# A change to a kernel

A Trainium2 kernel in raw Bass for eight cores. Each change is traced through the code before it is run; then its result is given, and at the end why.

## The inputs

From the reference program:

~~~python
kernel_name = 'mk_conv_preact_d2_conv_nhwc192_fe9032'
_drawn_inputs = setup_inputs
def setup_inputs(seed: int = 0):
    np.random.seed(seed)
    _w = jnp.asarray
    def _rec_inputs():
        import jax
        import jax.numpy as jnp
        _gk = jax.random.key(seed)
        x = -0.0003482 + 1 * jax.random.normal(jax.random.fold_in(_gk, 1), (4, 128, 192, 192), jnp.float32)
        return x
    x = _rec_inputs()
    def _L0_conv_setup():
        import jax, jax.numpy as jnp
        import numpy as np
        K_SIZE = 7
        key = jax.random.key(seed)
        k0, k1, k2, k3 = jax.random.split(key, 4)
        B, C, H, W = (4, 128, 192, 192)
        O, K = (128, K_SIZE)
        x = jax.random.normal(k0, (B, C, H, W), dtype=jnp.float32)
        offsets = jax.random.normal(k1, (B, K, H, W), dtype=jnp.float32) * 0.5
        tumor_center = jax.random.uniform(k2, (B, 2), dtype=jnp.float32) * H
        kernel_w = jax.random.normal(k3, (O * K, C), dtype=jnp.float32) / np.sqrt(C)
        kernel_b = jnp.zeros((O * K,), dtype=jnp.float32)
        return {'x': x, 'offsets': offsets, 'tumor_center': tumor_center, 'kernel_w': kernel_w, 'kernel_b': kernel_b}
    _L0_conv_all = _L0_conv_setup()
    _L0_conv_in = {k: v for k, v in _L0_conv_all.items() if k in ('offsets', 'tumor_center', 'kernel_w', 'kernel_b', )}
    del _L0_conv_all
    def _L1_conv_setup():
        import jax, jax.numpy as jnp
        import numpy as np
        K_SIZE = 7
        key = jax.random.key(seed)
        k0, k1, k2, k3 = jax.random.split(key, 4)
        B, C, H, W = (4, 128, 192, 192)
        O, K = (128, K_SIZE)
        x = jax.random.normal(k0, (B, C, H, W), dtype=jnp.float32)
        offsets = jax.random.normal(k1, (B, K, H, W), dtype=jnp.float32) * 0.5
        tumor_center = jax.random.uniform(k2, (B, 2), dtype=jnp.float32) * H
        kernel_w = jax.random.normal(k3, (O * K, C), dtype=jnp.float32) / np.sqrt(C)
        kernel_b = jnp.zeros((O * K,), dtype=jnp.float32)
        return {'x': x, 'offsets': offsets, 'tumor_center': tumor_center, 'kernel_w': kernel_w, 'kernel_b': kernel_b}
    _L1_conv_all = _L1_conv_setup()
    _L1_conv_in = {k: v for k, v in _L1_conv_all.items() if k in ('offsets', 'tumor_center', 'kernel_w', 'kernel_b', )}
    del _L1_conv_all
    return {
        "x": x,
        "L0_conv_offsets": _L0_conv_in["offsets"],
        "L0_conv_tumor_center": _L0_conv_in["tumor_center"],
        "L0_conv_kernel_w": _L0_conv_in["kernel_w"],
        "L0_conv_kernel_b": _L0_conv_in["kernel_b"],
        "L1_conv_offsets": _L1_conv_in["offsets"],
        "L1_conv_tumor_center": _L1_conv_in["tumor_center"],
        "L1_conv_kernel_w": _L1_conv_in["kernel_w"],
        "L1_conv_kernel_b": _L1_conv_in["kernel_b"],
    }
def setup_inputs(seed=0):
    import zlib
    import numpy as np
    out = dict(_drawn_inputs(seed))
    spreads = {'L0_conv_kernel_b': (0.0, 0.1), 'L1_conv_kernel_b': (0.0, 0.1)}
    factors = {}
    for name, (base, spread) in spreads.items():
        noise = np.random.default_rng([zlib.crc32(name.encode()), seed]).standard_normal(out[name].shape)
        drawn = base * np.exp(spread * noise) if base else spread * noise
        out[name] = jnp.asarray(drawn.astype(out[name].dtype))
    for name, factor in factors.items():
        out[name] = (out[name] * factor).astype(out[name].dtype)
    return out
~~~

## The kernel

This version passes the check below.

~~~python
from contextlib import ExitStack
import concourse.bass as bass
from concourse import mybir
F32 = mybir.dt.float32
F32R = mybir.dt.float32r
BF16 = mybir.dt.bfloat16
ALU = mybir.AluOpType
ACT = mybir.ActivationFunctionType
AX = mybir.AxisListType
CORES = 8
C = 128
TAPS = 7
ALL_GROUPS = 32
EPS = 1e-5
LAYERS = 2
ORDER = '00000011001100110011100110011111'
BATCHES = (((0,), ()), ((1,), ()), ((2, 3), ()), ((4, 5), (0, 1)), ((6, 7), (2, 3)), ((8, 9), (4, 5)), ((10, 11), (6, 7)), ((12, 13), (8, 9)), ((14, 15), (10, 11)), ((), (12, 13)), ((), (14, 15)))
HI0_SLOTS = (-1, -1, -1, 0, 0, 1, 4, 5, 8, 9, 13, 13, 15, 17, 18, 19)
SQUARE0_SLOTS = (-1, -1, 0, 0, 1, 1, 3, 4, 6, 6, 10, 12, 14, 17, 18, 20)
SQUARE1_SLOTS = (2, 2, 3, 5, 7, 9, 11, 12, 14, 16, 21, 21, 25, 25, 27, 28)
HI1_ON_ACT = (15,)
HI1_AHEAD = 2
HI_RING = (6, 4)
LO_RING = 4
S_RING = 2
SPREAD = (0.6, 0.95)
W1_AFTER = 3
EARLY = 2
WARM_UP = (6, 0, 2)
W1_SLOT = 1
SUM1_SLOT = 0
S_BANKS = 3
Z_BANKS = 2
UNITS = 2
STEPS = ("variance", "guarded variance", "inverse", "bias of s", "mean W 1", "correction", "std", "beta")
WINDOW = 7
GAPS = 4
class Plan:
    def __init__(self, groups):
        self.jobs = [(int(layer), ORDER[:p].count(layer)) for p, layer in enumerate(ORDER)]
        assert sorted(self.jobs) == [(layer, g) for layer in range(LAYERS) for g in range(groups)]
        self.slot = {job: p for p, job in enumerate(self.jobs)}
        self.chain_of, self.column, self.chains, columns = {}, {}, [], 0
        for n, batch in enumerate(BATCHES):
            batch_jobs = [(layer, g) for layer in range(LAYERS) for g in batch[layer]]
            for job in batch_jobs:
                self.chain_of[job], self.column[job] = n, columns
                columns += 1
            first = min(self.slot[job] for job in batch_jobs)
            fed = max(max(HI0_SLOTS[g], SQUARE0_SLOTS[g]) if layer == 0 else SQUARE1_SLOTS[g]
                      for layer, g in batch_jobs)
            fed = max(fed, first - 1 - WINDOW)
            if n > 1:
                fed = max(fed, self.chains[-1][2][-1] // GAPS)
            start, gaps = GAPS * (fed + 1), GAPS * (first - fed - 1)
            assert n == 0 or fed < first - 1, (n, fed, first)
            share = SPREAD[gaps > GAPS] * gaps / len(STEPS)
            self.chains.append((fed, first, [start + int(share * i) for i in range(len(STEPS))]))
        self.columns = columns
        self.act = {p: [] for p in range(-1, len(self.jobs))}
        for p, work in self.act.items():
            work += [("hi", 1, g) for g in HI1_ON_ACT if self.slot[1, g] == p + HI1_AHEAD]
            work += [("hi", 0, g) for g in range(groups) if HI0_SLOTS[g] == p]
            work += [("square", 0, g) for g in range(groups) if g > 0 and SQUARE0_SLOTS[g] == p]
            work += [("square", 1, g) for g in range(groups) if SQUARE1_SLOTS[g] == p]
        self.mean_squares = {p: [n for n, chain in enumerate(self.chains) if n > 0 and chain[0] + 1 == p]
                             for p in range(len(self.jobs))}
        self.roots = {(p, i): [] for p in range(len(self.jobs)) for i in range(2)}
        for n, (_, first, gaps) in enumerate(self.chains):
            if n > 0:
                p = gaps[STEPS.index("guarded variance")] // GAPS
                self.roots[(p + 1, 0) if p + 1 < first else (p, 1)].append(n)
    def count(self, kind, layer, g):
        done = 0
        for p in sorted(self.act):
            for k, l, i in self.act[p]:
                done += k == kind
                if (k, l, i) == (kind, layer, g):
                    return done
        raise KeyError((kind, layer, g))
def build(nc, x, w0, b0, w1, b1, out):
    GROUPS, _, N = x.shape
    COUNT = C * N
    S_COLS = N // S_BANKS
    UNIT = N // UNITS
    Z_COLS = UNIT // Z_BANKS
    plan = Plan(GROUPS)
    jobs, slot, chains = plan.jobs, plan.slot, plan.chains
    assert UNITS == 2 and max(S_COLS, Z_COLS) <= 512 and S_COLS * S_BANKS == Z_COLS * Z_BANKS * UNITS == N
    ctx = ExitStack()
    with ctx:
        def sb(name, shape, dt=F32):
            return ctx.enter_context(nc.sbuf_tensor(name, shape, dt))
        def sem(name):
            return ctx.enter_context(nc.semaphore(name))
        x_sb = sb("x_sb", [C, GROUPS, N])
        x_hi = [sb(f"x_hi{l}", [C, HI_RING[l], N], F32R) for l in range(LAYERS)]
        x_lo = sb("x_lo", [C, LO_RING, N], F32R)
        s_sb = sb("s_sb", [C, S_RING, N])
        act_junk = sb("act_junk", [C, 2, N], BF16)
        dve_junk = sb("dve_junk", [C, N], BF16)
        x_sums = sb("x_sums", [C, 2, GROUPS])
        y_sum = sb("y_sum", [C, UNITS, GROUPS])
        x1_squares = sb("x1_squares", [C, GROUPS])
        squared_mean = sb("squared_mean", [C, plan.columns])
        mean_w = sb("mean_w", [C, plan.columns])
        var = sb("var", [C, plan.columns])
        squared_root = sb("squared_root", [C, plan.columns])
        root = sb("root", [C, plan.columns])
        inv_var = sb("inv_var", [C, plan.columns])
        s_bias = sb("s_bias", [C, plan.columns])
        beta = sb("beta", [C, plan.columns])
        w_in = sb("w_in", [C, LAYERS, TAPS * C])
        b_in = sb("b_in", [C, LAYERS, TAPS])
        w_sum = sb("w_sum", [C, LAYERS, C])
        w_row = sb("w_row", [C, LAYERS])
        b_sum = sb("b_sum", [C, LAYERS])
        wt1 = sb("wt1", [C, C])
        wt_hi = sb("wt_hi", [C, LAYERS, C], F32R)
        wt_lo = sb("wt_lo", [C, LAYERS, C], F32R)
        ones = sb("ones", [C, 512], F32R)
        averaging = sb("averaging", [C, C])
        ident = sb("ident", [C, C])
        s_ps = ctx.enter_context(nc.psum_tensor("s_ps", [C, S_BANKS, 512], F32))
        z_ps = ctx.enter_context(nc.psum_tensor("z_ps", [C, UNITS, Z_BANKS, 512], F32))
        stat_ps = ctx.enter_context(nc.psum_tensor("stat_ps", [C, 512], F32))
        turned = (z_ps[:, 0, 0, 0:C], s_ps[:, S_BANKS - 1, S_COLS:S_COLS + C])
        correction = sb("correction", [C, plan.columns])
        std = sb("std", [C, plan.columns])
        raw_var = sb("raw_var", [C, plan.columns])
        x_loaded = [sem(f"x_loaded{g}") for g in range(GROUPS)]
        w_loaded = [sem(f"w_loaded{l}") for l in range(LAYERS)]
        stored = sem("stored")
        ident_ready = sem("ident_ready")
        consts_ready = sem("consts_ready")
        w_summed = [sem(f"w_summed{l}") for l in range(LAYERS)]
        w_turned = sem("w_turned")
        w_hi_ready = sem("w_hi_ready")
        w_ready = sem("w_ready")
        hi_ready = sem("hi_ready")
        hi1_ready = sem("hi1_ready")
        first_lo_ready = sem("first_lo_ready")
        lo_ready = sem("lo_ready")
        squared = sem("squared")
        first_squared = sem("first_squared")
        sums_ready = sem("sums_ready")
        s_ready = sem("s_ready")
        prod_ready = sem("prod_ready")
        y_ready = sem("y_ready")
        added = sem("added")
        stat_ready = sem("stat_ready")
        step_done = sem("step_done")
        mean_squared = sem("mean_squared")
        root_ready = sem("root_ready")
        def wait(e, s, value):
            if value > 0:
                e.wait_ge(s, value)
        def wait_step(e, n, name):
            e.wait_ge(step_done, len(STEPS) * n + STEPS.index(name) + 1)
        def span(n, layer=None):
            first = sum(len(groups) for batch in BATCHES[:n] for groups in batch)
            k0, k1 = (len(groups) for groups in BATCHES[n])
            at, end = {None: (0, k0 + k1), 0: (0, k0), 1: (k0, k0 + k1)}[layer]
            return slice(first + at, first + end), slice(at, end)
        def hi_of(layer, g):
            return x_hi[layer][:, g % HI_RING[layer]]
        def wait_hi(e, layer, g):
            if layer == 1 and g not in HI1_ON_ACT:
                e.wait_ge(hi1_ready, g + 1 - sum(i < g for i in HI1_ON_ACT))
            else:
                e.wait_ge(hi_ready, plan.count("hi", layer, g))
        def wait_hi_free(e, layer, g):
            if g >= HI_RING[layer]:
                e.wait_ge(prod_ready, UNITS * (slot[layer, g - HI_RING[layer]] + 1))
        def unit_of(tile, a):
            return tile[:, UNIT * a:UNIT * (a + 1)].rearrange("p (k n) -> p k n", k=Z_BANKS)
        block = ctx.enter_context(nc.Block())
        @block.sync
        def _(sp):
            for g in range(GROUPS):
                sp.dma_start(x_sb[:, g], x[g]).then_inc(x_loaded[g], 16)
                if g == W1_AFTER:
                    sp.dma_start(w_in[:, 1], w1.rearrange("(o k) c -> o (k c)", k=TAPS)).then_inc(w_loaded[1], 16)
                    sp.dma_start(b_in[:, 1], b1.rearrange("(o k) -> o k", k=TAPS)).then_inc(w_loaded[1], 16)
            for g in range(GROUPS - 1):
                sp.wait_ge(added, UNITS * (slot[1, g] + 1))
                sp.dma_start(out[g], x_sb[:, g]).then_inc(stored, 16)
            last = GROUPS - 1
            for a in range(UNITS):
                part = slice(UNIT * a, UNIT * (a + 1))
                sp.wait_ge(added, UNITS * slot[1, last] + a + 1)
                sp.dma_start(out[last][:, part], x_sb[:, last, part]).then_inc(stored, 16)
            sp.wait_ge(stored, 16 * (GROUPS + UNITS - 1))
        @block.scalar
        def _(act):
            def weights_hi(l):
                nc.scalar.activation(wt_hi[:, l], turned[l], ACT.Copy).then_inc(w_hi_ready, 1)
            def split_hi(layer, g):
                wait_hi_free(act, layer, g)
                if layer == 0:
                    act.wait_ge(x_loaded[g], 16)
                    nc.scalar.activation(hi_of(0, g), x_sb[:, g], ACT.Copy,
                                         accum_out=x_sums[:, 0, g:g + 1]).then_inc(hi_ready, 1)
                else:
                    act.wait_ge(added, UNITS * (slot[0, g] + 1))
                    nc.scalar.activation(hi_of(1, g), x_sb[:, g], ACT.Copy).then_inc(hi_ready, 1)
            def square(layer, g):
                n = plan.count("square", layer, g)
                if layer == 0:
                    act.wait_ge(x_loaded[g], 16)
                else:
                    act.wait_ge(added, UNITS * (slot[0, g] + 1))
                wait(act, squared, n - 2)
                to = x_sums[:, 1, g:g + 1] if layer == 0 else x1_squares[:, g:g + 1]
                nc.scalar.activation(act_junk[:, n % 2], x_sb[:, g], ACT.Square,
                                     accum_out=to).then_inc(squared, 1)
            def square_mean(n):
                of, at = span(n)
                act.wait_ge(stat_ready, n + 1)
                nc.scalar.activation(squared_mean[:, of], stat_ps[:, at], ACT.Square).then_inc(mean_squared, 1)
            def take_root(n):
                of, _ = span(n)
                wait_step(act, n, "guarded variance")
                nc.scalar.activation(root[:, of], var[:, of], ACT.Sqrt).then_inc(root_ready, 1)
                act.wait_ge(root_ready, 2 * n + 1)
                nc.scalar.activation(squared_root[:, of], root[:, of], ACT.Square).then_inc(root_ready, 1)
            def scale_sums(p):
                layer, g = jobs[p]
                column = plan.column[layer, g]
                wait_step(act, plan.chain_of[layer, g], "bias of s")
                act.wait_ge(sums_ready, p + 1)
                wait(act, y_ready, UNITS * (p + 1 - S_RING))
                nc.scalar.activation(s_sb[:, p % S_RING].rearrange("p (k n) -> p k n", k=S_BANKS),
                                     s_ps[:, :, 0:S_COLS], ACT.Identity, scale=inv_var[:, column:column + 1],
                                     bias=s_bias[:, column:column + 1]).then_inc(s_ready, 1)
            act.dma_start(w_in[:, 0], w0.rearrange("(o k) c -> o (k c)", k=TAPS)).then_inc(w_loaded[0], 16)
            act.dma_start(b_in[:, 0], b0.rearrange("(o k) -> o k", k=TAPS)).then_inc(w_loaded[0], 16)
            nc.scalar.preload_act_table(ACT.Sqrt)
            early = plan.act[-1]
            for kind, layer, g in early[:EARLY]:
                if kind == "hi":
                    split_hi(layer, g)
                else:
                    square(layer, g)
            act.wait_ge(w_turned, 1)
            weights_hi(0)
            for kind, layer, g in early[EARLY:]:
                if kind == "hi":
                    split_hi(layer, g)
                else:
                    square(layer, g)
            square_mean(0)
            take_root(0)
            for p in range(len(jobs)):
                if p == W1_SLOT:
                    act.wait_ge(sums_ready, p + 1)
                    nc.scalar.activation(wt1[:], turned[1], ACT.Copy).then_inc(w_hi_ready, 1)
                    weights_hi(1)
                scale_sums(p)
                for n in plan.mean_squares[p]:
                    square_mean(n)
                for n in plan.roots[p, 0]:
                    take_root(n)
                for kind, layer, g in plan.act[p]:
                    if kind == "hi":
                        split_hi(layer, g)
                    else:
                        square(layer, g)
                for n in plan.roots[p, 1]:
                    take_root(n)
        @block.gpsimd
        def _(pool):
            nc.gpsimd.memset(ident[:], 0.0).then_inc(ident_ready, 1)
            pool.wait_ge(ident_ready, 1)
            nc.gpsimd.affine_select(out=ident[:], in_=ident[:], compare_op=ALU.not_equal, fill=1.0, base=0,
                                    pattern=[[-1, C]], channel_multiplier=1).then_inc(ident_ready, 1)
            for p, (layer, g) in enumerate(jobs):
                ahead = p + 1
                if ahead < len(jobs) and jobs[ahead][0] == 1 and jobs[ahead][1] not in HI1_ON_ACT:
                    nxt = jobs[ahead][1]
                    pool.wait_ge(added, UNITS * (slot[0, nxt] + 1))
                    wait_hi_free(pool, 1, nxt)
                    nc.gpsimd.tensor_scalar(hi_of(1, nxt), x_sb[:, nxt], 1.0, 0.0, ALU.mult,
                                            ALU.add).then_inc(hi1_ready, 1)
                if p == W1_SLOT + 1:
                    pool.wait_ge(w_hi_ready, LAYERS + 1)
                    nc.gpsimd.tensor_tensor(wt_lo[:, 1], wt1[:], wt_hi[:, 1].bitcast(F32),
                                            ALU.subtract).then_inc(w_ready, 1)
                if p == 0:
                    continue
                wait_hi(pool, layer, g)
                wait(pool, prod_ready, UNITS * (p + 1 - LO_RING))
                nc.gpsimd.tensor_tensor(x_lo[:, p % LO_RING], x_sb[:, g], hi_of(layer, g).bitcast(F32),
                                        ALU.subtract).then_inc(lo_ready, 1)
        @block.tensor
        def _(pe):
            def turn_weights(l):
                pe.wait_ge(w_summed[l], 1)
                nc.tensor.transpose(turned[l], w_sum[:, l], ident[:]).then_inc(w_turned, 1)
            def add_channels(n):
                wait(pe, step_done, len(STEPS) * n)
                k = sum(len(groups) for groups in BATCHES[n])
                (_, at0), (_, at1) = span(n, 0), span(n, 1)
                mean_and_sq = stat_ps[:, 0:2 * k].rearrange("p (j g) -> p j g", j=2)
                for layer, groups in enumerate(BATCHES[n]):
                    for g in groups:
                        if (layer, g) == (0, 0):
                            pe.wait_ge(first_squared, 1)
                        else:
                            pe.wait_ge(squared, plan.count("square", layer, g))
                    if groups and layer == 0:
                        of = slice(groups[0], groups[-1] + 1)
                        pe.wait_ge(hi_ready, plan.count("hi", 0, groups[-1]))
                        mm = nc.tensor.matmul(mean_and_sq[:, :, at0], averaging[:], x_sums[:, :, of], start=True,
                                              stop=True)
                    if groups and layer == 1:
                        of = slice(groups[0], groups[-1] + 1)
                        pe.wait_ge(y_ready, UNITS * (slot[0, groups[-1]] + 1))
                        sums = (x_sums[:, 0, of], y_sum[:, 0, of], y_sum[:, 1, of])
                        for i, part in enumerate(sums):
                            nc.tensor.matmul(mean_and_sq[:, 0, at1], averaging[:], part, start=i == 0,
                                             stop=i == len(sums) - 1)
                        mm = nc.tensor.matmul(mean_and_sq[:, 1, at1], averaging[:], x1_squares[:, of], start=True,
                                              stop=True)
                mm.then_inc(stat_ready, 1)
            def channel_sums(p):
                layer, g = jobs[p]
                if p == 0:
                    pe.wait_ge(first_lo_ready, 1)
                else:
                    pe.wait_ge(lo_ready, p)
                wait_hi(pe, layer, g)
                wait(pe, s_ready, p)
                if p == W1_SLOT:
                    turn_weights(1)
                for part, tile in enumerate((hi_of(layer, g), x_lo[:, p % LO_RING])):
                    for k in range(S_BANKS):
                        mm = nc.tensor.matmul(s_ps[:, k, 0:S_COLS], ones[:, 0:C], tile[:, S_COLS * k:S_COLS * (k + 1)],
                                              start=part == 0, stop=part == 1)
                mm.then_inc(sums_ready, 1)
            def products(p, a):
                layer, g = jobs[p]
                hi, lo = hi_of(layer, g), x_lo[:, p % LO_RING]
                pe.wait_ge(w_ready, layer + 1)
                wait(pe, added, UNITS * (p - 1) + a + 1)
                terms = ((wt_hi, hi), (wt_hi, lo), (wt_lo, hi))
                for n, (wt, tile) in enumerate(terms):
                    for k in range(Z_BANKS):
                        mm = nc.tensor.matmul(z_ps[:, a, k, 0:Z_COLS], wt[:, layer], unit_of(tile, a)[:, k],
                                              start=n == 0, stop=n == len(terms) - 1)
                mm.then_inc(prod_ready, 1)
            def warm_up(count):
                for _ in range(count):
                    nc.tensor.matmul(z_ps[:, 1, 1], ones[:, 0:C], ones[:], start=True, stop=True)
            pe.wait_ge(consts_ready, 2)
            warm_up(WARM_UP[0])
            pe.wait_ge(ident_ready, 2)
            turn_weights(0)
            warm_up(WARM_UP[1])
            add_channels(0)
            warm_up(WARM_UP[2])
            channel_sums(0)
            for n, chain in enumerate(chains):
                if n > 0 and chain[0] < 0:
                    add_channels(n)
            for p in range(len(jobs)):
                products(p, 0)
                if p + 1 < len(jobs):
                    channel_sums(p + 1)
                products(p, 1)
                for n, chain in enumerate(chains):
                    if n > 0 and chain[0] == p:
                        add_channels(n)
        @block.vector
        def _(dve):
            def sum_taps(l):
                dve.wait_ge(w_loaded[l], 32)
                nc.vector.tensor_reduce(w_sum[:, l], w_in[:, l].rearrange("p (k c) -> p c k", k=TAPS), AX.X,
                                        ALU.add).then_inc(w_summed[l], 1)
                nc.vector.tensor_reduce(b_sum[:, l:l + 1], b_in[:, l], AX.X, ALU.add).then_inc(w_summed[l], 1)
                dve.wait_ge(w_summed[l], 1)
                nc.vector.tensor_reduce(w_row[:, l:l + 1], w_sum[:, l], AX.X, ALU.add).then_inc(w_summed[l], 1)
            def weights_lo():
                dve.wait_ge(w_hi_ready, 1)
                nc.vector.tensor_tensor(wt_lo[:, 0], turned[0], wt_hi[:, 0].bitcast(F32),
                                        ALU.subtract).then_inc(w_ready, 1)
            def step(n, i):
                name = STEPS[i]
                of, at = span(n)
                k = at.stop
                mean_ps, mean_sq = stat_ps[:, 0:k], stat_ps[:, k:2 * k]
                if name == "variance":
                    dve.wait_ge(mean_squared, n + 1)
                    op = nc.vector.scalar_tensor_tensor(out=raw_var[:, of], in0=mean_sq, scalar=EPS,
                                                        in1=squared_mean[:, of], op0=ALU.add, op1=ALU.subtract)
                if name == "guarded variance":
                    wait_step(dve, n, "variance")
                    op = nc.vector.tensor_scalar(var[:, of], raw_var[:, of], EPS, None, ALU.max)
                if name == "inverse":
                    wait_step(dve, n, "guarded variance")
                    op = nc.vector.reciprocal(inv_var[:, of], var[:, of])
                if name == "bias of s":
                    wait_step(dve, n, "inverse")
                    op = nc.vector.scalar_tensor_tensor(out=s_bias[:, of], in0=inv_var[:, of], scalar=-float(C),
                                                        in1=mean_ps, op0=ALU.mult, op1=ALU.mult)
                if name == "mean W 1":
                    for l in range(LAYERS):
                        if BATCHES[n][l]:
                            to, part = span(n, l)
                            dve.wait_ge(w_summed[l], 3)
                            op = nc.vector.tensor_scalar(mean_w[:, to], stat_ps[:, part], w_row[:, l:l + 1], None, ALU.mult)
                if name == "correction":
                    dve.wait_ge(root_ready, 2 * (n + 1))
                    op = nc.vector.scalar_tensor_tensor(out=correction[:, of], in0=inv_var[:, of], scalar=-0.5,
                                                        in1=squared_root[:, of], op0=ALU.mult, op1=ALU.mult)
                if name == "std":
                    wait_step(dve, n, "correction")
                    op = nc.vector.scalar_tensor_tensor(out=std[:, of], in0=correction[:, of], scalar=1.5,
                                                        in1=root[:, of], op0=ALU.add, op1=ALU.mult)
                if name == "beta":
                    wait_step(dve, n, "std")
                    for l in range(LAYERS):
                        if BATCHES[n][l]:
                            to, part = span(n, l)
                            op = nc.vector.scalar_tensor_tensor(
                                out=beta[:, to], in0=std[:, to], scalar=b_sum[:, l:l + 1], in1=mean_w[:, to],
                                op0=ALU.mult, op1=ALU.subtract)
                op.then_inc(step_done, 1)
            def steps_due(gap):
                for n, (_, _, gaps) in enumerate(chains):
                    for i in range(len(STEPS)):
                        if n > 0 and gaps[i] == gap:
                            step(n, i)
            def multiply(p, a):
                layer, g = jobs[p]
                column = plan.column[layer, g]
                dve.wait_ge(s_ready, p + 1)
                dve.wait_ge(prod_ready, UNITS * p + a + 1)
                z = z_ps[:, a, :, 0:Z_COLS]
                nc.vector.scalar_tensor_tensor(out=z, in0=z, scalar=beta[:, column:column + 1],
                                               in1=unit_of(s_sb[:, p % S_RING], a), op0=ALU.add, op1=ALU.mult,
                                               accum_out=None if layer else y_sum[:, a, g:g + 1]).then_inc(y_ready, 1)
            def add(p, a):
                layer, g = jobs[p]
                dve.wait_ge(y_ready, UNITS * p + a + 1)
                z, xs = z_ps[:, a, :, 0:Z_COLS], unit_of(x_sb[:, g], a)
                nc.vector.tensor_tensor(xs, z, xs, ALU.add).then_inc(added, 1)
            nc.vector.memset(ones[:].bitcast(F32), 1.0).then_inc(consts_ready, 1)
            nc.vector.memset(averaging[:], 1.0 / COUNT).then_inc(consts_ready, 1)
            sum_taps(0)
            dve.wait_ge(x_loaded[0], 16)
            nc.vector.scalar_tensor_tensor(out=dve_junk[:], in0=x_sb[:, 0], scalar=1.0, in1=x_sb[:, 0],
                                           op0=ALU.mult, op1=ALU.mult,
                                           accum_out=x_sums[:, 1, 0:1]).then_inc(first_squared, 1)
            wait_hi(dve, *jobs[0])
            nc.vector.tensor_tensor(x_lo[:, 0], x_sb[:, 0], hi_of(0, 0).bitcast(F32),
                                    ALU.subtract).then_inc(first_lo_ready, 1)
            for i in range(len(STEPS)):
                if STEPS[i] == "correction":
                    weights_lo()
                step(0, i)
            for p, (layer, g) in enumerate(jobs):
                if p == SUM1_SLOT:
                    sum_taps(1)
                wait_step(dve, plan.chain_of[layer, g], "beta")
                for a in range(UNITS):
                    multiply(p, a)
                    steps_due(GAPS * p + 2 * a)
                    add(p, a)
                    steps_due(GAPS * p + 2 * a + 1)
def kernel(x, L0_conv_offsets, L0_conv_tumor_center, L0_conv_kernel_w, L0_conv_kernel_b,
           L1_conv_offsets, L1_conv_tumor_center, L1_conv_kernel_w, L1_conv_kernel_b):
    import numpy as np
    import concourse.bacc as bacc
    from concourse.bass_utils import run_bass_kernel_spmd
    x = np.asarray(x)
    B, _, H, W = x.shape
    per_image = CORES // B
    groups, gw = ALL_GROUPS // per_image, W // ALL_GROUPS
    shared = {"w0": L0_conv_kernel_w, "b0": L0_conv_kernel_b, "w1": L1_conv_kernel_w, "b1": L1_conv_kernel_b}
    shared = {n: np.ascontiguousarray(a) for n, a in shared.items()}
    cut = x.reshape(B, C, H, per_image, groups, gw).transpose(0, 3, 4, 1, 2, 5)
    cut = np.ascontiguousarray(cut).reshape(CORES, groups, C, H * gw)
    nc = bacc.Bacc("TRN2", target_bir_lowering=False, num_devices=1, dynamic_dma_scratch_size=4096)
    arrays = {"x": cut[0], **shared}
    aps = [nc.dram_tensor(n, a.shape, mybir.dt.from_np(a.dtype), kind="ExternalInput").ap() for n, a in arrays.items()]
    out = nc.dram_tensor("out", cut[0].shape, mybir.dt.from_np(x.dtype), kind="ExternalOutput").ap()
    build(nc, *aps, out)
    run = run_bass_kernel_spmd(nc, [{"x": cut[i], **shared} for i in range(CORES)], core_ids=list(range(CORES)))
    joined = np.stack([run.results[i]["out"] for i in range(CORES)])
    joined = joined.reshape(B, per_image, groups, C, H, gw).transpose(0, 3, 4, 1, 2, 5)
    return np.ascontiguousarray(joined).reshape(B, C, H, W)
~~~

## The check

Each version is built for the chip and then run in the instruction-level simulator with its race detector on. The run must end, and the outputs must be finite and agree with the reference within bounds. A version can fail by a data race, a semaphore race, a deadlock, NaN or inf, wrong values, a read of memory that it has not written, or a refusal by the build. The simulator fills memory that was never written with NaN and refuses most reads of bytes that still belong to an earlier tile.

## Change 1, to the kernel above

~~~diff
--- before.py
+++ after.py
@@ -104,8 +104,6 @@
         x1_squares = sb("x1_squares", [C, GROUPS])
         squared_mean = sb("squared_mean", [C, plan.columns])
         mean_w = sb("mean_w", [C, plan.columns])
-        var = sb("var", [C, plan.columns])
-        squared_root = sb("squared_root", [C, plan.columns])
         root = sb("root", [C, plan.columns])
         inv_var = sb("inv_var", [C, plan.columns])
         s_bias = sb("s_bias", [C, plan.columns])
@@ -125,9 +123,8 @@
         z_ps = ctx.enter_context(nc.psum_tensor("z_ps", [C, UNITS, Z_BANKS, 512], F32))
         stat_ps = ctx.enter_context(nc.psum_tensor("stat_ps", [C, 512], F32))
         turned = (z_ps[:, 0, 0, 0:C], s_ps[:, S_BANKS - 1, S_COLS:S_COLS + C])
-        correction = sb("correction", [C, plan.columns])
-        std = sb("std", [C, plan.columns])
-        raw_var = sb("raw_var", [C, plan.columns])
+        names = ("var", "guarded var", "squared root", "correction", "std")
+        chain_ps = stat_ps[:, 64:64 + len(names) * 16].rearrange("p (i k) -> p i k", k=16)
         x_loaded = [sem(f"x_loaded{g}") for g in range(GROUPS)]
         w_loaded = [sem(f"w_loaded{l}") for l in range(LAYERS)]
         stored = sem("stored")
@@ -162,6 +159,8 @@
             k0, k1 = (len(groups) for groups in BATCHES[n])
             at, end = {None: (0, k0 + k1), 0: (0, k0), 1: (k0, k0 + k1)}[layer]
             return slice(first + at, first + end), slice(at, end)
+        def step_ps(name, at):
+            return chain_ps[:, names.index(name), at]
         def hi_of(layer, g):
             return x_hi[layer][:, g % HI_RING[layer]]
         def wait_hi(e, layer, g):
@@ -219,11 +218,11 @@
                 act.wait_ge(stat_ready, n + 1)
                 nc.scalar.activation(squared_mean[:, of], stat_ps[:, at], ACT.Square).then_inc(mean_squared, 1)
             def take_root(n):
-                of, _ = span(n)
+                of, at = span(n)
                 wait_step(act, n, "guarded variance")
-                nc.scalar.activation(root[:, of], var[:, of], ACT.Sqrt).then_inc(root_ready, 1)
+                nc.scalar.activation(root[:, of], step_ps("guarded var", at), ACT.Sqrt).then_inc(root_ready, 1)
                 act.wait_ge(root_ready, 2 * n + 1)
-                nc.scalar.activation(squared_root[:, of], root[:, of], ACT.Square).then_inc(root_ready, 1)
+                nc.scalar.activation(step_ps("squared root", at), root[:, of], ACT.Square).then_inc(root_ready, 1)
             def scale_sums(p):
                 layer, g = jobs[p]
                 column = plan.column[layer, g]
@@ -391,18 +390,18 @@
                 mean_ps, mean_sq = stat_ps[:, 0:k], stat_ps[:, k:2 * k]
                 if name == "variance":
                     dve.wait_ge(mean_squared, n + 1)
-                    op = nc.vector.scalar_tensor_tensor(out=raw_var[:, of], in0=mean_sq, scalar=EPS,
+                    op = nc.vector.scalar_tensor_tensor(out=step_ps("var", at), in0=mean_sq, scalar=EPS,
                                                         in1=squared_mean[:, of], op0=ALU.add, op1=ALU.subtract)
                 if name == "guarded variance":
                     wait_step(dve, n, "variance")
-                    op = nc.vector.tensor_scalar(var[:, of], raw_var[:, of], EPS, None, ALU.max)
+                    op = nc.vector.tensor_scalar(step_ps("guarded var", at), step_ps("var", at), EPS, None, ALU.max)
                 if name == "inverse":
                     wait_step(dve, n, "guarded variance")
-                    op = nc.vector.reciprocal(inv_var[:, of], var[:, of])
+                    op = nc.vector.reciprocal(inv_var[:, of], step_ps("guarded var", at))
                 if name == "bias of s":
                     wait_step(dve, n, "inverse")
-                    op = nc.vector.scalar_tensor_tensor(out=s_bias[:, of], in0=inv_var[:, of], scalar=-float(C),
-                                                        in1=mean_ps, op0=ALU.mult, op1=ALU.mult)
+                    op = nc.vector.scalar_tensor_tensor(out=s_bias[:, of], in0=mean_ps, scalar=-float(C),
+                                                        in1=inv_var[:, of], op0=ALU.mult, op1=ALU.mult)
                 if name == "mean W 1":
                     for l in range(LAYERS):
                         if BATCHES[n][l]:
@@ -410,12 +409,13 @@
                             dve.wait_ge(w_summed[l], 3)
                             op = nc.vector.tensor_scalar(mean_w[:, to], stat_ps[:, part], w_row[:, l:l + 1], None, ALU.mult)
                 if name == "correction":
+                    wait_step(dve, n, "inverse")
                     dve.wait_ge(root_ready, 2 * (n + 1))
-                    op = nc.vector.scalar_tensor_tensor(out=correction[:, of], in0=inv_var[:, of], scalar=-0.5,
-                                                        in1=squared_root[:, of], op0=ALU.mult, op1=ALU.mult)
+                    op = nc.vector.scalar_tensor_tensor(out=step_ps("correction", at), in0=step_ps("squared root", at),
+                                                        scalar=-0.5, in1=inv_var[:, of], op0=ALU.mult, op1=ALU.mult)
                 if name == "std":
                     wait_step(dve, n, "correction")
-                    op = nc.vector.scalar_tensor_tensor(out=std[:, of], in0=correction[:, of], scalar=1.5,
+                    op = nc.vector.scalar_tensor_tensor(out=step_ps("std", at), in0=step_ps("correction", at), scalar=1.5,
                                                         in1=root[:, of], op0=ALU.add, op1=ALU.mult)
                 if name == "beta":
                     wait_step(dve, n, "std")
@@ -423,7 +423,7 @@
                         if BATCHES[n][l]:
                             to, part = span(n, l)
                             op = nc.vector.scalar_tensor_tensor(
-                                out=beta[:, to], in0=std[:, to], scalar=b_sum[:, l:l + 1], in1=mean_w[:, to],
+                                out=beta[:, to], in0=step_ps("std", part), scalar=b_sum[:, l:l + 1], in1=mean_w[:, to],
                                 op0=ALU.mult, op1=ALU.subtract)
                 op.then_inc(step_done, 1)
             def steps_due(gap):
~~~

### Trace

1. The diff, in order.
 - SBUF tiles `var` and `squared_root` are removed.
 - SBUF tiles `correction`, `std` and `raw_var` are removed. `names` (five entries) and `chain_ps`, columns 64 to 143 of `stat_ps`, are added.
 - `step_ps(name, at)` picks one 16-column row of `chain_ps`.
 - `take_root`: Sqrt now reads PSUM "guarded var", and Square now writes PSUM "squared root".
 - "variance", "guarded variance" and "inverse": the variance values move to PSUM.
 - "bias of s": `in0` and `in1` are swapped.
 - "correction": a wait on "inverse" is added, with its output and `in0` in PSUM.
 - "std": output and `in0` in PSUM.
 - "beta": `in0` is `step_ps("std", part)`.

2. Geometry. `stat_ps` is `[C, 512]` fp32, so 2048 bytes per partition, one bank. 5 * 16 = 80 columns, and 64 + 80 = 144 <= 512. The statistics use columns 0 to 2k-1. The largest batch has k = 4, so they stop at column 7. Rows start at columns 64, 80, 96, 112 and 128, and `at` is at most `slice(0, 4)`. No bytes overlap. The old SBUF tiles indexed `of`, unique to a chain; the new rows are reused by every chain from local column 0. `part` for layer 1 of batch 3 is 2:4, and "std" was written over 0:4, so the indexing agrees.

3. Operand legality. Could a Vector instruction now have two PSUM tensor inputs, of which the second would read as zeros? "variance": `mean_sq` PSUM, `squared_mean` SBUF. "bias of s": `mean_ps` PSUM, `inv_var` SBUF. "correction": "squared root" PSUM, `inv_var` SBUF. "std": "correction" PSUM, `root` SBUF. "beta": "std" PSUM, `mean_w` SBUF. One each. All writes are fp32, and GpSimd touches none of them. Legal.

4. Arithmetic. "bias of s" is (mean * -C) * inv_var, the same product up to rounding. The swapped "correction" is (root² * -0.5) * inv_var, also the same. Values do not change materially.

5. First write before first read, and reuse. "guarded var" is written under `step_done` 8n+2 and read by ACT after `wait_step(act, n, "guarded variance")`. "squared root" is written with `root_ready` 2n+2 and read after `dve.wait_ge(root_ready, 2 * (n + 1))`. Can chain n+1 overwrite rows still being read? The PE waits for `step_done` 8(n+1) before chain n+1's matmuls, then `stat_ready`, `mean_squared` and "variance" follow. ACT's accesses of chain n finished before its "correction". Bytes are ordered. The PE's `start=True` clears written-bits over the bank, not data, and these rows are never accumulated by a matmul. Closed.

6. The bank as a whole. Which engines touch `stat_ps`, and what separates them? PE to ACT: `stat_ready`. ACT `square_mean` to DVE "variance": `mean_squared`. DVE to the next PE write: `step_done`. Before the change, `take_root` read and wrote only SBUF, so ACT was out of this bank from `mean_squared` onward while DVE read `mean_ps` freely. Now ACT is back in it twice, through Sqrt's input and Square's output.

7. Chain 0 by hand. DVE runs steps 0 to 7 in sequence. After "guarded variance", `step_done` is 2. That value releases both `wait_step(act, 0, "guarded variance")` for Sqrt, which reads column 80, and `wait_step(dve, n, "guarded variance")` for `reciprocal`, also reading column 80. Neither waits for the other. The Trainium skill's PSUM page counts ACT and DVE reads of one bank in the same quadrants as a collision too.

8. Continuing chain 0. ACT waits for `root_ready` 1 and Square then writes column 96. DVE meanwhile does "inverse", "bias of s" (waits for `step_done` 3, reads column 0) and "mean W 1" (waits for `w_summed[0]` 3, reads column 0). Is any of these held for Square? The first DVE wait on `root_ready` is in "correction", after all of them. `weights_lo` waits only for `w_hi_ready` 1, and comes after "mean W 1". In the other direction Square waits only for `root_ready` 1, which ACT itself raised. So a PSUM write by ACT is unordered with three DVE reads of the same bank, on all 128 partitions.

9. Chain 1. `fed` is -1, `first` is 1, the share is 0.6 * 4 / 8 = 0.3, and the gaps are 0,0,0,0,1,1,1,2. "variance" through "bias of s" run back to back in gap 0. `plan.roots` places the root at (0, 1), after ACT's work of slot 0. "mean W 1" follows in gap 1. ACT's own queue position adds delay but no ordering; still nothing links "inverse", "bias of s" or "mean W 1" with `take_root(1)`.

10. A middle and the last chain. Chain 3: `fed` 2, `first` 4, gaps 12,12,12,12,13,13,13,14, root at (3, 1): the same shape. Chain 10: slots 30 and 31, `fed` 28, start 116, gaps 116,116,116,116,117,117,117,118, with its root at (29, 1). The same pairs remain open.

11. The added `wait_step(dve, n, "inverse")`. Does it close the bank question? It orders "correction" after DVE's own `reciprocal`, with `step_done` at least 8n+3. It constrains neither ACT against "inverse" nor the two `mean_ps` readers. "correction", "std" and "beta" are after both ACT instructions through `root_ready`, so they are safe.

12. Other banks. `products` and `multiply` on `z_ps` work by unit on disjoint bank pairs, and `s_ps` alternates through `sums_ready` and `s_ready`; the diff leaves both alone. No wait is removed, the added one waits for DVE's own earlier "inverse", for which "bias of s" already waits, and the semaphore counts do not change, so no deadlock or ambiguous count arises. SBUF shrinks.

13. Weighing. Operands, indices, values and byte ordering hold. What remains is ACT in the `stat_ps` bank at the same time as DVE: Sqrt's read beside `reciprocal`, and Square's write beside "inverse", "bias of s" and "mean W 1". The missing order is present in every chain and first in chain 0, before any output exists. The forecast is a PSUM bank conflict reported by the race detector; the doubt left is whether the detector flags different addresses in one bank when the instructions do not overlap in time.

Verdict before the run: it fails with a data race (chance of passing: 17 in 100).

### Result

The version failed with a data race.

~~~text
PsumBankConflict: PSUM bank conflict (core 0): Activation READ(stat_ps) and the earlier DVE READ(stat_ps) both use PSUM bank 7, partitions 0-31, and nothing orders them: the earlier instruction is DVE instruction #10 and engine Activation is only synchronized with DVE instructions through #9.
Prior Instruction I-1514 : DVE Reciprocal wait:S[step_done]>=2 out=[dt.float32@inv_var_set:[[32, 128], [1, 1]]] in=[dt.float32@stat_ps_set+80:[[512, 128], [1, 1]]]  update:S[step_done]++1
Current Instruction I-123 : ACT Activation wait:S[step_done]>=2 out=[dt.float32@root_set:[[32, 128], [1, 1]]] in=[dt.float32@stat_ps_set+80:[[512, 128], [1, 1]], 0, 1, 0] func=ActivationFunctionType.Sqrt  update:S[root_ready]++1
~~~

## Trying a fix

Step 7 found it: I-123, ACT's Sqrt, and I-1514, DVE's reciprocal, both wait only for step_done 2. Step 8 names the companions. Waiting in take_root for "mean W 1" (8n+5) puts both ACT accesses after all three DVE steps; root_ready already holds "correction".

~~~diff
--- before.py
+++ after.py
@@ -220,5 +220,5 @@
             def take_root(n):
                 of, at = span(n)
-                wait_step(act, n, "guarded variance")
+                wait_step(act, n, "mean W 1")
                 nc.scalar.activation(root[:, of], step_ps("guarded var", at), ACT.Sqrt).then_inc(root_ready, 1)
                 act.wait_ge(root_ready, 2 * n + 1)
~~~

ACT enters the bank after DVE's "mean W 1" and leaves before "correction". The new risk is a deadlock: chains 1, 2, 3 and 10 reach "mean W 1" in the root's own slot, after add(p, 0); chains 4 to 9 reach it one slot before the root. Neither needs later ACT work, and weights_hi(0) precedes take_root(0). PSUM written-bits under the new columns leave some doubt. Chance of passing: 88 in 100.

The patched version passed the check.

The pass confirms that `take_root` can wait for "mean W 1" without a deadlock and that the check finds no further fault; it was not run on a chip. It cures the fault: both ACT accesses now fall between "mean W 1" and "correction". All three DVE steps read this bank, so the added order is needed. Given up is the freedom of Sqrt and Square to run beside them. All values stay in PSUM, and no other place needs mending.

## Why change 1 failed

The rule comes from the message and from the Trainium skill's PSUM page: two engines in one bank and quadrant must be ordered, reads against reads included. In the passing kernel `take_root` waited for the same count, but `var` and `squared_root` were SBUF tiles, so `take_root` never entered the bank.

A chip would be exposed too. The skill page measured `PSUM_COLLISION` and wrong data for overlapping ScalarE and VectorE reads. Whether these short instructions overlap here was not run.

The trace in hindsight. Step 7 decided it, with the pair that was reported. The gap lists of step 9 and step 10, for chains 1, 3 and 10, and their root places recount correctly.

Steps 7, 8 and 13 leave out that Sqrt's read is also unordered with the `mean_ps` reads of "bias of s" and "mean W 1". A wait for "inverse" alone would therefore have left bank conflicts open; the patched version waits past all three.

The doubt of step 13 is settled in part: the checker asks for order, and two reads suffice. The reported pair reads the same address, so this run does not show a report for different addresses, though the message names the bank and partitions as what the two share. Square's unordered PSUM write (step 8) was not reported, since the run stopped earlier; the patched version orders it by the same wait, as Square follows Sqrt through `root_ready`.

To carry over. When small per-step values move from SBUF into a PSUM bank that another engine's step also uses, list every access to that bank by TensorE, ScalarE and VectorE, reads included, and find the wait ordering each pair that two different engines make in one quadrant. A shared producer's count orders neither consumer against the other.
